# FFN stage: the down-projection input product and its absolute maximum, rebuilt on fused multiply-and-reduce instructions with a scratch tile

A Trainium2 kernel in raw Bass, reviewed for correctness before it was run.

## The reference

~~~python
import numpy as np
import jax
import jax.numpy as jnp
def _softmax(x, axis=-1):
    return jax.nn.softmax(x, axis=axis)
def _gelu(x):
    return jax.nn.gelu(x, approximate=True)
def _silu(x):
    return jax.nn.silu(x)
def _sigmoid(x):
    return jax.nn.sigmoid(x)
def _layernorm(x, axis=-1, eps=1e-05):
    m = jnp.mean(x, axis=axis, keepdims=True)
    v = jnp.var(x, axis=axis, keepdims=True)
    return (x - m) / jnp.sqrt(v + eps)
def _scatter_add(tgt, idx, src, axis=0):
    return tgt.at[idx].add(src)
def _segment_sum(src, seg, n):
    return jax.ops.segment_sum(src, seg, n)
kernel_name = 'mk_flamingo_gated_d1_seqx_r4_252bfd'
def setup_inputs(seed: int=0):
    np.random.seed(seed)
    _w = jnp.asarray
    def _rec_inputs():
        import jax
        import jax.numpy as jnp
        _rk = jax.random.key(seed)
        x = -0.000125 + 0.9999 * jax.random.normal(jax.random.fold_in(_rk, 1), (16, 128, 256), jnp.float32)
        _lenS = 128 - jax.random.randint(jax.random.fold_in(_rk, 7), (16,), 0, max(1, 128 // 4) + 1, jnp.int32)
        _lenS2 = 128 - jax.random.randint(jax.random.fold_in(_rk, 8), (16,), 0, max(1, 128 // 4) + 1, jnp.int32)
        _ctx_2048P = jax.random.normal(jax.random.fold_in(_rk, 11), (16, 16, 512), jnp.float32)
        _ctx_2048c = jax.random.dirichlet(jax.random.fold_in(_rk, 511), 0.3 * jnp.ones((16,), jnp.float32), (16, 128))
        _ctx_2048t = jnp.einsum('bsk,bkd->bsd', _ctx_2048c, _ctx_2048P)
        _ctx_2048t = _ctx_2048t * jax.lax.rsqrt(jnp.mean(jnp.square(_ctx_2048t)) + 1e-12) * 0.953939
        ctx_2048 = -1.39393e-06 + 0.999914 * (_ctx_2048t + 0.3 * jax.random.normal(jax.random.fold_in(_rk, 611), (16, 128, 512), jnp.float32))
        _g = jax.random.normal(jax.random.fold_in(_rk, 9001), (2, 1), jnp.float32)
        _g = jnp.sign(_g) * jnp.maximum(jnp.abs(_g), 1.0) + (_g == 0) * 1.0
        g_xattn = _g[0]
        g_ffn = _g[1]
        return (x, ctx_2048, g_xattn, g_ffn)
    x, ctx_2048, g_xattn, g_ffn = _rec_inputs()
    def _L0_xattn_setup():
        import jax, jax.numpy as jnp
        import numpy as np
        B, N, DIM = (8, 1024, 256)
        M, CTX = (64, 512)
        HEADS, DH = (16, 64)
        INNER = HEADS * DH
        EPS = 1e-06
        def _split_heads(t):
            b, n, _ = t.shape
            return t.reshape(b, n, HEADS, DH).transpose(0, 2, 1, 3)
        key = jax.random.key(seed)
        ks = jax.random.split(key, 6)
        x = jax.random.normal(ks[0], (B, N, DIM), dtype=jnp.float32)
        context = jax.random.normal(ks[1], (B, M, CTX), dtype=jnp.float32)
        Wq = jax.random.normal(ks[2], (DIM, INNER), dtype=jnp.float32) / np.sqrt(DIM)
        Wkv = jax.random.normal(ks[3], (CTX, 2 * INNER), dtype=jnp.float32) / np.sqrt(CTX)
        null_kv = jax.random.normal(ks[4], (2, DH), dtype=jnp.float32) / np.sqrt(2.0)
        Wout = jax.random.normal(ks[5], (INNER, DIM), dtype=jnp.float32) / np.sqrt(INNER)
        ln_scale = jnp.ones((DIM,), dtype=jnp.float32)
        ln_bias = jnp.zeros((DIM,), dtype=jnp.float32)
        return {'x': x, 'context': context, 'Wq': Wq, 'Wkv': Wkv, 'null_kv': null_kv, 'Wout': Wout, 'ln_scale': ln_scale, 'ln_bias': ln_bias}
    _L0_xattn_all = _L0_xattn_setup()
    _L0_xattn_in = {k: v for k, v in _L0_xattn_all.items() if k in ('Wq', 'Wkv', 'null_kv', 'Wout', 'ln_scale', 'ln_bias')}
    del _L0_xattn_all
    def _L0_ffn_setup():
        import jax, jax.numpy as jnp
        import numpy as np
        BLOCK = 32
        W_BITS = 4
        ACT_BITS = 16
        def act_qdq(x):
            qmax = 2.0 ** (ACT_BITS - 1) - 1.0
            scale = jnp.maximum(jnp.max(jnp.abs(x)) / qmax, 1e-12)
            return jnp.clip(jnp.round(x / scale), -qmax - 1.0, qmax) * scale
        def fixed_qdq_u16(x):
            scale = 1.0 / 65536.0
            return jnp.clip(jnp.round(x / scale), 0.0, 65535.0) * scale
        def lpbq_dequant(w):
            O, I = w.shape
            qmax = 2.0 ** (W_BITS - 1) - 1.0
            wb = w.reshape(O, I // BLOCK, BLOCK)
            s = jnp.maximum(jnp.max(jnp.abs(wb), axis=-1, keepdims=True) / qmax, 1e-12)
            wq = jnp.clip(jnp.round(wb / s), -qmax - 1.0, qmax) * s
            return wq.reshape(O, I)
        key = jax.random.key(seed)
        k1, k2, k3, k4 = jax.random.split(key, 4)
        B, S, H, I = (2, 1024, 256, 768)
        x = jax.random.normal(k1, (B, S, H), jnp.float32)
        w_gate = jax.random.normal(k2, (I, H), jnp.float32) * 0.02
        w_up = jax.random.normal(k3, (I, H), jnp.float32) * 0.02
        w_down = jax.random.normal(k4, (H, I), jnp.float32) * 0.02
        return {'x': x, 'w_gate': w_gate, 'w_up': w_up, 'w_down': w_down}
    _L0_ffn_all = _L0_ffn_setup()
    _L0_ffn_in = {k: v for k, v in _L0_ffn_all.items() if k in ('w_gate', 'w_up', 'w_down')}
    del _L0_ffn_all
    return {'x': x, 'ctx_2048': ctx_2048, 'g_xattn': g_xattn, 'g_ffn': g_ffn, 'L0_xattn_Wq': _L0_xattn_in['Wq'], 'L0_xattn_Wkv': _L0_xattn_in['Wkv'], 'L0_xattn_null_kv': _L0_xattn_in['null_kv'], 'L0_xattn_Wout': _L0_xattn_in['Wout'], 'L0_xattn_ln_scale': _L0_xattn_in['ln_scale'], 'L0_xattn_ln_bias': _L0_xattn_in['ln_bias'], 'L0_ffn_w_gate': _L0_ffn_in['w_gate'], 'L0_ffn_w_up': _L0_ffn_in['w_up'], 'L0_ffn_w_down': _L0_ffn_in['w_down']}
def reference(x, ctx_2048, g_xattn, g_ffn, L0_xattn_Wq, L0_xattn_Wkv, L0_xattn_null_kv, L0_xattn_Wout, L0_xattn_ln_scale, L0_xattn_ln_bias, L0_ffn_w_gate, L0_ffn_w_up, L0_ffn_w_down):
    import jax
    import jax.numpy as jnp
    def _L0_xattn_ref(x, context, Wq, Wkv, null_kv, Wout, ln_scale, ln_bias):
        import jax, jax.numpy as jnp
        import numpy as np
        B, N, DIM = (8, 1024, 256)
        M, CTX = (64, 512)
        HEADS, DH = (16, 64)
        INNER = HEADS * DH
        EPS = 1e-06
        def _split_heads(t):
            b, n, _ = t.shape
            return t.reshape(b, n, HEADS, DH).transpose(0, 2, 1, 3)
        scale = DH ** (-0.5)
        b = x.shape[0]
        q = _split_heads(jnp.einsum('bnd,df->bnf', x, Wq))
        kv = jnp.einsum('bmc,cf->bmf', context, Wkv)
        k, v = jnp.split(kv, 2, axis=-1)
        k, v = (_split_heads(k), _split_heads(v))
        nk = jnp.broadcast_to(null_kv[0], (b, HEADS, 1, DH))
        nv = jnp.broadcast_to(null_kv[1], (b, HEADS, 1, DH))
        k = jnp.concatenate((nk, k), axis=-2)
        v = jnp.concatenate((nv, v), axis=-2)
        q = q * scale
        sim = jnp.einsum('bhid,bhjd->bhij', q, k)
        attn = jax.nn.softmax(sim, axis=-1)
        out = jnp.einsum('bhij,bhjd->bhid', attn, v)
        out = out.transpose(0, 2, 1, 3).reshape(b, -1, INNER)
        out = jnp.einsum('bnf,fd->bnd', out, Wout)
        mu = jnp.mean(out, axis=-1, keepdims=True)
        var = jnp.var(out, axis=-1, keepdims=True)
        out = (out - mu) * jax.lax.rsqrt(var + EPS) * ln_scale + ln_bias
        return out
    def _L0_ffn_ref(x, w_gate, w_up, w_down):
        import jax, jax.numpy as jnp
        import numpy as np
        BLOCK = 32
        W_BITS = 4
        ACT_BITS = 16
        def act_qdq(x):
            qmax = 2.0 ** (ACT_BITS - 1) - 1.0
            scale = jnp.maximum(jnp.max(jnp.abs(x)) / qmax, 1e-12)
            return jnp.clip(jnp.round(x / scale), -qmax - 1.0, qmax) * scale
        def fixed_qdq_u16(x):
            scale = 1.0 / 65536.0
            return jnp.clip(jnp.round(x / scale), 0.0, 65535.0) * scale
        def lpbq_dequant(w):
            O, I = w.shape
            qmax = 2.0 ** (W_BITS - 1) - 1.0
            wb = w.reshape(O, I // BLOCK, BLOCK)
            s = jnp.maximum(jnp.max(jnp.abs(wb), axis=-1, keepdims=True) / qmax, 1e-12)
            wq = jnp.clip(jnp.round(wb / s), -qmax - 1.0, qmax) * s
            return wq.reshape(O, I)
        x = act_qdq(x)
        up = act_qdq(x @ lpbq_dequant(w_up).T)
        gate = act_qdq(x @ lpbq_dequant(w_gate).T)
        sig = fixed_qdq_u16(jax.nn.sigmoid(gate))
        gate = act_qdq(gate * sig)
        o = act_qdq(gate * up)
        return o @ lpbq_dequant(w_down).T
    x = x + jnp.tanh(g_xattn[0]) * _L0_xattn_ref(_layernorm(x, axis=-1), ctx_2048, L0_xattn_Wq, L0_xattn_Wkv, L0_xattn_null_kv, L0_xattn_Wout, L0_xattn_ln_scale, L0_xattn_ln_bias)
    x = x + jnp.tanh(g_ffn[0]) * _L0_ffn_ref(_layernorm(x, axis=-1), L0_ffn_w_gate, L0_ffn_w_up, L0_ffn_w_down)
    return x
_drawn_inputs = setup_inputs
def setup_inputs(seed=0):
    import zlib
    import numpy as np
    out = dict(_drawn_inputs(seed))
    spreads = {'L0_xattn_ln_scale': (1.0, 0.2), 'L0_xattn_ln_bias': (0.0, 0.1)}
    factors = {'L0_xattn_null_kv': 5.376}
    for name, (base, spread) in spreads.items():
        noise = np.random.default_rng([zlib.crc32(name.encode()), seed]).standard_normal(out[name].shape)
        drawn = base * np.exp(spread * noise) if base else spread * noise
        out[name] = jnp.asarray(drawn.astype(out[name].dtype))
    for name, factor in factors.items():
        out[name] = (out[name] * factor).astype(out[name].dtype)
    return out
~~~

## The kernel before

This version passed the check below.

Parts that the change does not touch are left out, as marked.

~~~python
from contextlib import ExitStack
import concourse.bass as bass
from concourse import mybir
ALU = mybir.AluOpType
ACT = mybir.ActivationFunctionType
AX = mybir.AxisListType
F32 = mybir.dt.float32
F32R = mybir.dt.float32r
I16 = mybir.dt.int16
U16 = mybir.dt.uint16
I32 = mybir.dt.int32
P = 128
EPS_LN = 1e-5
EPS_OUT = 1e-6
QMAX = 32767.0
WMAX = 7.0
WBLOCK = 32
MIN_SCALE = 1e-12
RSQRT_MAGIC = 1597463007.0
NEWTON = 3
TERMS = ((0, 0), (0, 1), (1, 0))
def wait(engine, sem, value):
# ... lines 23 to 39 left out
def gated_cross_attention_ffn(nc, x, ctx, g_xattn, g_ffn, Wq, Wkv, null_kv, Wout, ln_scale, ln_bias,
                              w_gate, w_up, w_down, out):
    B, S, D = x.shape
    C = ctx.shape[1] * ctx.shape[2]
    INNER = Wq.shape[1]
    DH = null_kv.shape[1]
    HEADS = INNER // DH
    I = w_gate.shape[0]
    GB = 2
    NG = B // GB
    TG = GB * S
    KD, KC, KF = D // P, C // P, INNER // P
    NS = KF
    KI = I // P
    NT = B * S // P
    QW = S + 2
    NK = S + 1
    NBK = I * D // P // WBLOCK
    SCALE = float(DH) ** -0.5
    PRO = (["X", "q0", "q2", "q4", "q6", "k0", "k2", "k4", "k6"] +
           ["V00", "V10", "V01", "V11", "X", "W"])
    PRO_BEFORE = {2: 1, 4: 1, 5: 1, 6: 2, 7: 1, 8: 1, 9: 1}
    PLAN = ([["Q0"], ["Q1"], ["Q2"], ["Q3"], ["Q4"], ["Q5", "V00"], ["Q6", "V10"], ["Q7", "X"]],
            ["V01", "null", "V11", "C", "W"])
    PLAN_PENULT = ([["Q0"], ["Q1"], ["Q2"], ["Q3"], ["Q4"], ["V00"], ["Q5"], ["Q6"]], ["null", "V10", "W"])
    PLAN_FINAL = ([["V01"], ["V11"], ["Q7", "F0"], ["F1"], ["F2"], ["F3"], ["F4"], ["F5", "F6"]],
                  ["null", "F7", "F8", "W"])
    BODY, PENULT, FINAL = ([u for step in steps + [tail] for u in step if u not in ("null", "C")]
                           for steps, tail in (PLAN, PLAN_PENULT, PLAN_FINAL))
    LOOPED = NG - 2
# ... lines 70 to 95 left out
            return (units(g)[1] + pos) % 2
        return (len(PRO) + pos) % 2
    def feeds(g):
        return not isinstance(g, int) or g < LOOPED
    x_t = x.rearrange("b s d -> s b d")
    out_t = out.rearrange("b s d -> s b d")
    x2_dram = nc.dram_tensor("x2_scratch", (B, S, D), F32, kind="Internal").ap()
    x2_t = x2_dram.rearrange("b s d -> s b d")
    keep, att, ffn = ExitStack(), ExitStack(), ExitStack()
    with keep:
        stack = [keep]
        def sb(name, shape, dt=F32):
            return stack[0].enter_context(nc.sbuf_tensor(name, shape, dt))
        def sem(name):
            return keep.enter_context(nc.semaphore(name))
        ident = sb("ident", [P, P])
        ones = sb("ones", [1, P])
        gates = sb("gates", [P, 2])
        mean_var = sb("mean_var", [P, NT, 2])
        x2_max = sb("x2_max", [P, NT])
        x2_min = sb("x2_min", [P, NT])
        pause = sb("pause", [P, 1])
        spare = sb("spare", [P, 1])
        small = sb("small", [P, 32])
        stack[0] = att
        wv = [sb(f"wv{i}", [P, KC, INNER], F32R) for i in range(2)]
        craw = sb("craw", [P, KC, TG])
        wk = [sb(f"wk{i}", [P, KC, INNER], F32R) for i in range(2)]
        wq = [sb(f"wq{i}", [P, KD, INNER], F32R) for i in range(2)]
        wout = [sb(f"wout{i}", [P, KF, D], F32R) for i in range(2)]
        fraw = sb("fraw", [P, 3, NBK, WBLOCK])
        fint = sb("fint", [P, NBK, WBLOCK], I16)
        fs = sb("fs", [P, 2, NBK])
        qk = sb("qk", [P, NS, 2 * GB, QW])
        v = sb("v", [P, GB, NS, P])
        xnT = [sb(f"xnT{i}", [P, KD, TG], F32R) for i in range(2)]
        ctxT = [sb(f"ctxT{i}", [P, KC, TG], F32R) for i in range(2)]
        wnull = [sb(f"wnull{i}", [HEADS, D], F32R) for i in range(2)]
        nullT = [sb(f"nullT{i}", [HEADS, TG], F32R) for i in range(2)]
        gs = sb("gs", [P, D])
        gb = sb("gb", [P, D])
        nmax = sb("nmax", [P, 2, 4])
        rowsum = sb("rowsum", [P, 2, 4])
        rinv = sb("rinv", [P, 2, 4])
        pnull = sb("pnull", [P, GB, HEADS])
        bn = sb("bn", [P, 4, 6])
        mv = sb("mv", [P, 4, 2])
        rs = sb("rs", [P, 8, 2])
        xa = sb("xa", [P, GB, D])
        xr = sb("xr", [P, GB, D])
        y = sb("y", [P, GB, D])
        late = ExitStack()
        stack[0] = late
        probs = sb("probs", [P, 2, 4, QW])
        pT = sb("pT", [P, 2, 4, P])
        oT = [sb(f"oT{i}", [P, KF, TG], F32R) for i in range(2)]
        late.close()
        stack[0] = late = ExitStack()
        NST = 7
        STW = 1024
        stage = sb("stage", [P, NST, STW])
        nkw = sb("nkw", [P, NS * GB, 2])
        nvm = sb("nvm", [P, KF, HEADS])
        nvr = [sb(f"nvr{i}", [P, KF, HEADS], F32R) for i in range(2)]
        ncol = sb("ncol", [P, 2])
        late.close()
        att.close()
        CH = 1024
        NCH = KI * B * S // CH
        HC = CH // 2
        GS = 6
        stack[0] = ffn
        early = ExitStack()
        stack[0] = early
        wg = [sb(f"wg{i}", [P, KD, I], F32R) for i in range(2)]
        wu = [sb(f"wu{i}", [P, KD, I], F32R) for i in range(2)]
        early.close()
        stack[0] = ffn
        oI = [sb("oI0", [P, 2, KI, 512], F32R)]
        wd = [sb(f"wd{i}", [P, KI, D], F32R) for i in range(2)]
        early = ExitStack()
        stack[0] = early
        x2all = sb("x2all", [P, NT, D])
        early.close()
        stack[0] = ffn
        up = sb("up", [P, KI, B * S])
        early = ExitStack()
        stack[0] = early
        oI.append(sb("oI1", [P, 2, KI, 512], F32R))
        early.close()
        early = ExitStack()
        stack[0] = early
        oI1_place = sb("oI1_place", [P, 2, KI, 512])
        xlast = sb("xlast", [P, 2, 2, D])
        early.close()
        stack[0] = ffn
        xT = [sb(f"xT{i}", [P, KD, B * S], F32R) for i in range(2)]
        gate = sb("gate", [P, KI, B * S])
        tgi = sb("tgi", [P, GS, HC], I16)
        tsi = sb("tsi", [P, GS, HC], U16)
        tui = sb("tui", [P, 4, CH], I16)
        early = ExitStack()
        stack[0] = early
        tsg = sb("tsg", [P, 4, HC])
        early.close()
        stack[0] = ffn
        tpi = sb("tpi", [P, 4, CH], I16)
        xi = sb("xi", [P, 2, 2, D], I16)
        early = ExitStack()
        stack[0] = early
        xf = sb("xf", [P, 2, 2, D])
        early.close()
        stack[0] = ffn
        yout = sb("yout", [P, 2, 2, D])
        xres = sb("xres", [P, 2, 2, D])
        fa = sb("fa", [P, 4, NT])
        rs3 = sb("rs3", [P, 4, NT])
        amax = sb("amax", [P, 4, 2 * 4 * KI])
        ffn.close()
        bank = [keep.enter_context(nc.psum_tensor(f"bank{i}", [P, 512], F32)) for i in range(8)]
        score_bank = [[bank[0], bank[1]], [bank[2], bank[3]]]
        pt_bank, pv_bank = bank[4], bank[5]
        unit_bank = [bank[6], bank[7]]
        stage_in = [sem(f"stage_in{i}") for i in range(NST)]
        wsplit_hi, wsplit_lo = sem("wsplit_hi"), sem("wsplit_lo")
        const_in, const_ready, null_ready = sem("const_in"), sem("const_ready"), sem("null_ready")
        ident_ready, ident_zero, tanh_done = sem("ident_ready"), sem("ident_zero"), sem("tanh_done")
        ctx_hi, ctx_lo = sem("ctx_hi"), sem("ctx_lo")
        x_in, ctx_in, xres_in, x2_out = sem("x_in"), sem("ctx_in"), sem("xres_in"), sem("x2_out")
        xn_ready = sem("xn_ready")
        unit_done, unit_hi, unit_lo, w_free = sem("unit_done"), sem("unit_hi"), sem("unit_lo"), sem("w_free")
        scores_done, max_done, exp_done = sem("scores_done"), sem("max_done"), sem("exp_done")
        rinv_done, norm_done, pnull_done = sem("rinv_done"), sem("norm_done"), sem("pnull_done")
        pt_done, pt_copied, null_hi = sem("pt_done"), sem("pt_copied"), sem("null_hi")
        pv_done, ot_hi, ot_lo = sem("pv_done"), sem("ot_hi"), sem("ot_lo")
        ln1_chain, ln2_chain, ln3_chain = sem("ln1_chain"), sem("ln2_chain"), sem("ln3_chain")
        prep_chain, fchain = sem("prep_chain"), sem("fchain")
        xgb_ready, x2_ready, x2_stats = sem("xgb_ready"), sem("x2_ready"), sem("x2_stats")
        fraw_in = [sem(f"fraw_in{i}") for i in range(3)]
        fint_ready, fw_ready = sem("fint_ready"), sem("fw_ready")
        gm_t, gm_1, gm_b, scale_ready = sem("gm_t"), sem("gm_1"), sem("gm_b"), sem("scale_ready")
        x2all_in, xaffine, xi_first, xi_ready = sem("x2all_in"), sem("xaffine"), sem("xi_first"), sem("xi_ready")
        xf_ready, xt_done, xt_hi, xt_lo = sem("xf_ready"), sem("xt_done"), sem("xt_hi"), sem("xt_lo")
        gu_done, gu_out, gu_max = sem("gu_done"), sem("gu_out"), sem("gu_max")
        gi_ready, sg_ready, si_ready, p_ready = sem("gi_ready"), sem("sg_ready"), sem("si_ready"), sem("p_ready")
        pi_scalar, pi_pool, ui_ready = sem("pi_scalar"), sem("pi_pool"), sem("ui_ready")
        o_made, o_max, oi_ready = sem("o_made"), sem("o_max"), sem("oi_ready")
        oh_ready, ol_ready = sem("oh_ready"), sem("ol_ready")
        down_done, fin_scaled, y_ready, y_last = sem("down_done"), sem("fin_scaled"), sem("y_ready"), sem("y_last")
        xres_ld = [sem(f"xres_ld{i}") for i in range(2)]
        y_out = [sem(f"y_out{i}") for i in range(2)]
        y_out_last, xlast_in = sem("y_out_last"), sem("xlast_in")
        block = keep.enter_context(nc.Block())
        wq_r = Wq.rearrange("(k p) f -> p k f", p=P)
        wkv_r = Wkv.rearrange("(k p) f -> p k f", p=P)
        wout_r = Wout.rearrange("(k p) f -> p k f", p=P)
        pieces = [([w[:, k, :] for w in wq], wq_r[:, k, :], SCALE, None) for k in range(KD)]
        pieces += [([w[:, k, :] for w in wk], wkv_r[:, k, 0:INNER], 1.0, None) for k in range(KC)]
        pieces += [([w[:, k, :] for w in wv], wkv_r[:, k, INNER:], 1.0, None) for k in range(KC)]
        pieces += [([w[:, 4 * j:4 * j + 4, :] for w in wout], wout_r[:, 4 * j:4 * j + 4, :], 1.0, 4) for j in range(2)]
        NPC = len(pieces)
        READY_Q, READY_K, READY_V = KD, KD + KC, KD + 2 * KC
        def stage_view(i, fold):
            s = stage[:, i % NST, :]
            return s if fold is None else s.rearrange("p (a b) -> p a b", a=fold)
        fw_r = [w.rearrange("(j p) h -> p j h", p=P) for w in (w_gate, w_up, w_down)]
        def unit_view(kind, hl):
            if kind[0] == "Q":
                return qk[:, int(kind[1]), :, 0:S]
            if kind[0] in "qk":
                c, a = int(kind[1]), GB * "qk".index(kind[0])
                return qk[:, c:c + 2, a:a + GB, 0:S]
            if kind[0] == "V":
                b, h = int(kind[1]), int(kind[2])
                return v[:, b, 4 * h:4 * h + 4, :].rearrange("p c d -> p (c d)")
            if kind == "X":
                return xnT[hl][:, :, :]
            i = int(kind[1])
            m, r = i // 3, i % 3
            if m < 2:
                return (wg, wu)[m][hl][:, :, 2 * r * P:(2 * r + 2) * P]
            return wd[hl][:, 2 * r:2 * r + 2, :]
        def unit_psum(kind, bk):
            if kind[0] == "Q":
                return bk[:, :].rearrange("p (a s) -> p a s", s=S)
            if kind[0] in "qk":
                return bk[:, :].rearrange("p (c a s) -> p c a s", c=2, s=S)
            if kind[0] == "V":
                return bk[:, :]
            return bk[:, :].rearrange("p (a s) -> p a s", s=2 * P)
        def gate_piece(n):
            return gate[:, n % KI, n // KI * HC:(n // KI + 1) * HC]
        def by_vector(q):
            return q % 6 == 5
        def pool_made(q):
            return sum(not by_vector(i) for i in range(q + 1))
        def rounded_by_scalar(q):
            return q % 3 != 0
        def up_chunk(q):
            return up[:, :, :].rearrange("p j t -> p (j t)")[:, q * CH:(q + 1) * CH]
        def rounded(engine, q):
            engine.wait_ge(ui_ready, q + 1)
            if rounded_by_scalar(q):
                engine.wait_ge(pi_scalar, sum(rounded_by_scalar(i) for i in range(q + 1)))
            else:
                engine.wait_ge(pi_pool, q // 3 + 1)
        def up_piece(n):
            return up[:, n % KI, n // KI * HC:(n // KI + 1) * HC]
        def oint(n):
            return tui[:, 2 + n % 4 // 2, n % 2 * HC:(n % 2 + 1) * HC]
        @block.sync
        def _(sp):
            sp.dma_start(xa[:, :, :], x_t[:, 0:GB, :]).then_inc(x_in, 16)
            for i, (_, src, _, fold) in enumerate(pieces):
                if i >= NST:
                    sp.wait_ge(wsplit_lo, i - NST + 1)
                sp.dma_start(stage_view(i, fold), src).then_inc(stage_in[i % NST], 16)
                if i == READY_Q - 1:
                    sp.dma_start(craw[:, :, :], ctx[0, :, :, :]).then_inc(ctx_in, 16)
                if i == 6:
                    sp.wait_ge(unit_done, 1)
                    sp.dma_start(xa[:, :, :], x_t[:, GB:2 * GB, :]).then_inc(x_in, 16)
                if i == 7:
                    sp.wait_ge(ctx_lo, 1)
                    sp.dma_start(craw[:, :, :], ctx[1, :, :, :]).then_inc(ctx_in, 16)
            for m in range(3):
                sp.dma_start(fraw[:, m, :, :].rearrange("p n w -> p (n w)").rearrange(
                    "p (j h) -> p j h", j=(KI, KI, 2)[m]), fw_r[m]).then_inc(fraw_in[m], 16)
            def group_dma(g):
                if feeds(g):
                    sp.wait_ge(unit_done, g * len(BODY) + len(PRO) - 1)
                    sp.dma_start(xa[:, :, :], x_t[:, bass.ds((g + 2) * GB, GB), :]).then_inc(x_in, 16)
                    sp.wait_ge(ctx_lo, g + 2)
                    sp.dma_start(craw[:, :, :], ctx[bass.ds(g + 2, 1), :, :, :].rearrange(
                        "o p k t -> p (o k) t")).then_inc(ctx_in, 16)
                if not (isinstance(g, int) and g == 0):
                    sp.wait_ge(x2_ready, g)
                    sp.dma_start(x2_t[:, bass.ds((g - 1) * GB, GB), :], y[:, :, :]).then_inc(x2_out, 16)
                sp.dma_start(xr[:, :, :], x_t[:, bass.ds(g * GB, GB), :]).then_inc(xres_in, 16)
            group_dma(0)
            with sp.Fori(1, LOOPED) as g:
                group_dma(g)
# ... lines 338 to 367 left out
        def _(pe):
# ... lines 369 to 461 left out
            def scores(g, c):
# ... lines 463 to 465 left out
                for b in range(GB):
                    for h in range(2):
                        rows = slice(h * DH, (h + 1) * DH)
                        last = mm(score_bank[c % 2][h][:, b * QW:b * QW + QW], qk[rows, c, b, 0:S],
                                  qk[rows, c, GB + b, 0:QW], start=True, stop=True)
                last.then_inc(scores_done, 1)
            def prob_transposes(g, c):
# ... lines 473 to 483 left out
            def values(g, c):
                wait(pe, pt_copied, g * (NS + 1) + c + 1)
                wait(pe, ot_lo, g * NS + c)
                for b in range(GB):
                    for h in range(2):
                        rows = slice(h * DH, (h + 1) * DH)
                        last = mm(pv_bank[rows, b * S:(b + 1) * S], v[:, b, c, rows],
                                  pT[:, c % 2, 2 * h + b, :], start=True, stop=True)
                last.then_inc(pv_done, 1)
            for pos in range(len(PRO)):
# ... lines 494 to 523 left out
            def global_max(n):
                pe.wait_ge(gm_t, 2 * n + 1)
                nc.tensor.transpose(bank[0][0:1, 0:P], small[:, 0:1], ident[:, :]).then_inc(gm_1, 1)
                pe.wait_ge(gm_t, 2 * n + 2)
                mm(bank[1][:, 0:1], ones[:, :], small[0:1, 1:2], start=True, stop=True).then_inc(gm_b, 1)
            def x_transposes(t):
                pe.wait_ge(xf_ready, t + 1)
# ... lines 531 to 576 left out
        def _(act):
            act_copy = ACT.Copy
            def high(dst, src, scale=1.0):
                return nc.scalar.activation(dst, src, act_copy, scale=scale)
            def split(g, pos):
                seq, first = units(g)
# ... lines 583 to 661 left out
            def x_float(t):
                act.wait_ge(xi_ready if t else xi_first, max(t, 1))
                if t >= 2:
                    act.wait_ge(xt_done, t - 1)
# ... lines 666 to 696 left out
            def sigmoid(q):
# ... lines 698 to 703 left out
                nc.scalar.activation(tsg[:, q % 4, 0:n], tgi[:, q % GS, 0:n], ACT.Sigmoid,
                                     scale=small[:, 10:11]).then_inc(sg_ready, 1)
            for q in range(4):
                gu(1, q)
# ... lines 708 to 711 left out
            def up_integers(q):
                if q >= 4:
                    act.wait_ge(o_made, q - 3)
                nc.scalar.activation(tui[:, q % 4, :], up_chunk(q), act_copy, scale=small[:, 12:13]).then_inc(ui_ready, 1)
            act.wait_ge(scale_ready, 2)
            for q in range(4):
                up_integers(q)
            act.wait_ge(scale_ready, 3)
            for q in range(NCH):
                if rounded_by_scalar(q):
                    if q >= 4:
                        act.wait_ge(o_made, q - 3)
                    nc.scalar.activation(tpi[:, q % 4, :], gate_c[:, q * CH:(q + 1) * CH], act_copy,
                                         scale=small[:, 16:17]).then_inc(pi_scalar, 1)
                if q >= 4:
                    up_integers(q)
# ... lines 728 to 735 left out
            for n in range(4 * KI):
                act.wait_ge(oi_ready, n + 1)
                tg, j = n // KI, n % KI
                if tg >= 2 and j == 0:
# ... lines 740 to 746 left out
        def _(dve):
            V = nc.vector
# ... lines 749 to 766 left out
            NRS = 2 + 3 * NEWTON
# ... lines 768 to 851 left out
            def x2_range(g, src):
                V.tensor_reduce(x2_max[:, bass.ds(g * GB, GB)], src, AX.X, ALU.max)
                V.tensor_reduce(x2_min[:, bass.ds(g * GB, GB)], src, AX.X, ALU.min).then_inc(x2_stats, 1)
            def maxima(g, c):
                dve.wait_ge(scores_done, g * NS + c + 1)
                for h in range(2):
                    last = V.tensor_reduce(nmax[:, c % 2, 2 * h:2 * h + 2],
                                           score_bank[c % 2][h][:, 0:GB * QW].rearrange(
                                               "p (b s) -> p b s", b=GB)[:, :, 0:NK],
                                           AX.X, ALU.max, negate=True)
                last.then_inc(max_done, 1)
            def inverse_sums(g, c):
# ... lines 864 to 875 left out
            def weight_scales(m):
                dve.wait_ge(fraw_in[m], 16)
                wait(dve, fw_ready, m)
                w = fraw[:, m, :, :]
                V.tensor_reduce(fs[:, 0, :], w, AX.X, ALU.max, apply_absolute_value=True).then_inc(fchain, 1)
                dve.wait_ge(fchain, 3 * m + 1)
                V.tensor_scalar(fs[:, 0, :], fs[:, 0, :], 1.0 / WMAX, MIN_SCALE, ALU.mult, ALU.max).then_inc(fchain, 1)
                dve.wait_ge(fchain, 3 * m + 2)
                V.reciprocal(fs[:, 1, :], fs[:, 0, :]).then_inc(fchain, 1)
# ... lines 885 to 1013 left out
            def link(ins):
                fc[0] += 1
                ins.then_inc(fchain, 1)
                dve.wait_ge(fchain, fc[0])
            def s1(i):
                return small[:, i:i + 1]
            def global_max(n):
                dve.wait_ge(gm_1, n + 1)
                V.reduce_max(small[0:1, 1:2], bank[0][0:1, 0:P], AX.X).then_inc(gm_t, 1)
                dve.wait_ge(gm_b, n + 1)
            dve.wait_ge(x2_stats, 2 * NG)
            r = [rs3[:, i, :] for i in range(3)]
            rsqrt_start(link, mean_var[:, :, 1], r, EPS_LN)
            rsqrt_end(link, r)
            link(V.tensor_tensor(fa[:, 0, :], x2_max[:, :], mean_var[:, :, 0], ALU.subtract))
            link(V.tensor_tensor(fa[:, 1, :], mean_var[:, :, 0], x2_min[:, :], ALU.subtract))
            link(V.tensor_tensor(fa[:, 0, :], fa[:, 0, :], fa[:, 1, :], ALU.max))
            link(V.tensor_tensor(fa[:, 0, :], fa[:, 0, :], rs3[:, 0, :], ALU.mult))
            V.reduce_max(s1(0), fa[:, 0, :], AX.X).then_inc(gm_t, 1)
            global_max(0)
            link(V.tensor_scalar(s1(4), bank[1][:, 0:1], 1.0 / QMAX, MIN_SCALE, ALU.mult, ALU.max))
            link(V.reciprocal(s1(5), s1(4)))
            link(V.tensor_scalar(fa[:, 2, :], rs3[:, 0, :], s1(5), None, ALU.mult))
            link(V.scalar_tensor_tensor(out=fa[:, 3, :], in0=mean_var[:, :, 0], scalar=-1.0, in1=fa[:, 2, :],
                                        op0=ALU.mult, op1=ALU.mult))
            V.memset(pause[:, :], 0.0).then_inc(xaffine, 1)
            dve.wait_ge(x2all_in, 16)
            for b in range(2):
                last = V.tensor_scalar(xi[:, 0, b, :], x2all[:, b, :], fa[:, 2, b:b + 1], fa[:, 3, b:b + 1],
                                       ALU.mult, ALU.add)
            last.then_inc(xi_first, 1)
            def x_low(t):
                dve.wait_ge(xt_hi, t + 1)
                low(xT[1][:, :, t * TG:(t + 1) * TG], unit_bank[t % 2][:, :].rearrange("p (k s) -> p k s", k=KD),
                    xT[0][:, :, t * TG:(t + 1) * TG]).then_inc(xt_lo, 1)
            def gu_maximum(m, n):
                tg, j = n // KI, n % KI
                q = m * 4 * KI + n
                dve.wait_ge(gu_out, q + 1)
                src = (gate, up)[m][:, j, tg * 512:(tg + 1) * 512]
                if m == 0:
                    V.tensor_reduce(amax[:, 0, n:n + 1], src, AX.X, ALU.max)
                    return V.tensor_reduce(amax[:, 0, 4 * KI + n:4 * KI + n + 1], src, AX.X, ALU.min, negate=True)
                return V.tensor_reduce(amax[:, 1, n:n + 1], src, AX.X, ALU.max, apply_absolute_value=True)
            def scale_column(src):
                V.reduce_max(s1(0), src, AX.X).then_inc(gm_t, 1)
            def scale_row(n):
                dve.wait_ge(gm_1, n + 1)
                V.reduce_max(small[0:1, 1:2], bank[0][0:1, 0:P], AX.X).then_inc(gm_t, 1)
            def scale_values(n, factor_q, s, r, factor):
                dve.wait_ge(gm_b, n + 1)
                link(V.tensor_scalar(s1(s), bank[1][:, 0:1], factor_q, MIN_SCALE, ALU.mult, ALU.max))
                link(V.reciprocal(s1(3), s1(s)))
                V.tensor_scalar(s1(r), s1(3), factor, None, ALU.mult).then_inc(scale_ready, 1)
            def scale(n, src, factor_q, s, r, factor):
                scale_column(src)
                scale_row(n)
                scale_values(n, factor_q, s, r, factor)
            link(V.tensor_scalar(s1(7), s1(4), 1.0 / QMAX, None, ALU.mult))
            for t in range(2):
                x_low(t)
            for n in range(4 * KI):
                last = gu_maximum(0, n)
                if n in (1, 3):
                    x_low(2 + n // 2)
                if n in (KI - 1, 2 * KI - 1):
                    x_low(4 + 2 * (n // KI))
                    x_low(5 + 2 * (n // KI))
            link(last)
            link(V.reduce_max(s1(6), amax[:, 0, 0:4 * KI], AX.X))
            scale(1, amax[:, 0, :], s1(7), 10, 11, s1(4))
            link(V.tensor_scalar(s1(14), s1(10), 1.0 / 65536.0, None, ALU.mult))
            link(V.tensor_scalar(s1(8), s1(14), 1.0 / QMAX, None, ALU.mult))
            gate_c = gate[:, :, :].rearrange("p j t -> p (j t)")
            up_c = up[:, :, :].rearrange("p j t -> p (j t)")
            ahead = 5
            for q in range(ahead):
                gu_maximum(1, q).then_inc(gu_max, 1)
            for q in range(4 * KI):
                if by_vector(q):
                    dve.wait_ge(sg_ready, q + 1)
                    link(V.tensor_scalar(tsi[:, q % GS, :], tsg[:, q % 4, :], 65536.0, None, ALU.mult))
                else:
                    dve.wait_ge(si_ready, pool_made(q))
                V.tensor_tensor_reduce(gate_piece(q), tgi[:, q % GS, :], tsi[:, q % GS, :], -1.0, 0.0,
                                       ALU.mult, ALU.max, amax[:, 2, q:q + 1]).then_inc(p_ready, 1)
                if q + ahead < 4 * KI:
                    gu_maximum(1, q + ahead).then_inc(gu_max, 1)
                if q == 4 * KI - 4:
                    dve.wait_ge(gu_max, 4 * KI)
                    scale_column(amax[:, 1, 0:4 * KI])
                if q == 4 * KI - 3:
                    scale_row(2)
                if q == 4 * KI - 2:
                    scale_values(2, s1(7), 13, 12, s1(4))
            dve.wait_ge(si_ready, pool_made(4 * KI))
            V.tensor_tensor(amax[:, 2, 4 * KI:4 * KI + 1], tgi[:, 4 * KI % GS, 0:1], tsi[:, 4 * KI % GS, 0:1],
                            ALU.mult).then_inc(p_ready, 1)
            dve.wait_ge(p_ready, 4 * KI + 1)
            scale(3, amax[:, 2, 0:4 * KI + 1], s1(8), 15, 16, s1(14))
            link(V.tensor_scalar(s1(17), s1(15), s1(13), None, ALU.mult))
            link(V.tensor_scalar(s1(9), s1(17), 1.0 / QMAX, None, ALU.mult))
            link(V.tensor_scalar(s1(22), s1(17), -1.0, None, ALU.mult))
            def product_maximum(q):
                dve.wait_ge(o_made, q + 1)
                return V.tensor_reduce(amax[:, 3, q:q + 1], up_chunk(q), AX.X, ALU.max, apply_absolute_value=True)
            for q in range(NCH):
                rounded(dve, q)
                V.tensor_tensor(up_chunk(q), tpi[:, q % 4, :], tui[:, q % 4, :], ALU.mult).then_inc(o_made, 1)
                if q:
                    product_maximum(q - 1).then_inc(o_max, 1)
            product_maximum(NCH - 1).then_inc(o_max, 1)
            dve.wait_ge(o_max, NCH)
            scale(4, amax[:, 3, 0:NCH], s1(9), 18, 19, s1(22))
            V.tensor_scalar(s1(20), s1(18), gates[:, 1:2], None, ALU.mult).then_inc(scale_ready, 1)
            dve.wait_ge(scale_ready, 5)
            def o_integers(n):
                wait(dve, ol_ready, n - 3)
                V.tensor_scalar(oint(n), up_piece(n), s1(19), None, ALU.mult).then_inc(oi_ready, 1)
            for n in range(2):
                o_integers(n)
            for n in range(4 * KI):
                tg, j = n // KI, n % KI
                if n + 2 < 4 * KI:
                    o_integers(n + 2)
                dve.wait_ge(oh_ready, n + 1)
                low(oI[1][:, tg % 2, j, :], oint(n), oI[0][:, tg % 2, j, :]).then_inc(ol_ready, 1)
            for t in range(6, 8):
                dve.wait_ge(down_done, 2 * t + 2)
                dve.wait_ge(xlast_in, 16)
                for b in range(2):
                    last = V.scalar_tensor_tensor(out=xlast[:, t % 2, b, :], in0=bank[(2 * t + b) % 8][:, 0:D],
                                                  scalar=s1(20), in1=xlast[:, t % 2, b, :], op0=ALU.mult, op1=ALU.add)
                last.then_inc(y_last, 1)
        @block.gpsimd
        def _(pool):
            G = nc.gpsimd
            row = lambda a: a.rearrange("(o n) -> o n", o=1)
            G.memset(ident[:, :], 0.0).then_inc(ident_zero, 1)
            pool.wait_ge(ident_zero, 1)
            G.affine_select(out=ident[:, :], in_=ident[:, :], compare_op=ALU.not_equal, fill=1.0, base=0,
                            pattern=[[-1, P]], channel_multiplier=1).then_inc(ident_ready, 1)
            pool.dma_start(gates[:, 0:1], row(g_xattn).to_broadcast([P, 1])).then_inc(const_in, 16)
            pool.dma_start(gates[:, 1:2], row(g_ffn).to_broadcast([P, 1])).then_inc(const_in, 16)
            pool.dma_start(gs[:, :], row(ln_scale).to_broadcast([P, D])).then_inc(const_in, 16)
            pool.dma_start(gb[:, :], row(ln_bias).to_broadcast([P, D])).then_inc(const_in, 16)
            with nc.allow_non_contiguous_dma(reason="one null key and value, 128 numbers"):
                for h in range(2):
                    pool.dma_start(ncol[h * DH:(h + 1) * DH, :], null_kv.rearrange("t d -> d t")).then_inc(const_in, 16)
            def normalise(g, c):
                pool.wait_ge(rinv_done, g * NS + c + 1)
                G.tensor_tensor(probs[:, c % 2, :, 0:S], probs[:, c % 2, :, 0:S],
                                rinv[:, c % 2, :].rearrange("p (u o) -> p u o", o=1).to_broadcast([P, 4, S]),
                                ALU.mult).then_inc(norm_done, 1)
                if c == 0 and not (isinstance(g, int) and g == 0):
                    wait(pool, pt_done, g * (NS + 1))
                G.tensor_tensor(pnull[:, :, 2 * c:2 * c + 2].rearrange("p b h -> p h b"),
                                probs[:, c % 2, :, S].rearrange("p (h b) -> p h b", h=2),
                                rinv[:, c % 2, :].rearrange("p (h b) -> p h b", h=2), ALU.mult).then_inc(pnull_done, 1)
            normalise(0, 0)
            pool.wait_ge(const_ready, 1)
            def group(g):
                for c in range(1, NS):
                    if c == 6:
                        pool.wait_ge(xres_in, 16 * (g + 1))
                        G.tensor_tensor(xr[:, :, :], xr[:, :, :],
                                        gb[:, :].rearrange("p (o d) -> p o d", o=1).to_broadcast([P, GB, D]),
                                        ALU.add).then_inc(xgb_ready, 1)
                    normalise(g, c)
                if not (isinstance(g, int) and g == NG - 1):
                    normalise(g + 1, 0)
            group(0)
            with pool.Fori(1, LOOPED) as g:
                group(g)
            group(NG - 2)
            group(NG - 1)
            pool.wait_ge(xaffine, 1)
            pool.wait_ge(x2all_in, 16)
            for t in range(1, NT // 2):
                if t >= 2:
                    pool.wait_ge(xf_ready, t - 1)
                for b in range(2):
                    n = 2 * t + b
                    last = G.tensor_scalar(xi[:, t % 2, b, :], x2all[:, n, :], fa[:, 2, n:n + 1], fa[:, 3, n:n + 1],
                                           ALU.mult, ALU.add)
                last.then_inc(xi_ready, 1)
            gate_c = gate[:, :, :].rearrange("p j t -> p (j t)")
            up_c = up[:, :, :].rearrange("p j t -> p (j t)")
            pool.wait_ge(scale_ready, 1)
            def gate_integers(q):
                if q >= GS:
                    pool.wait_ge(p_ready, q - GS + 1)
                n, src = (HC, gate_piece(q)) if q < 4 * KI else (1, small[:, 6:7])
                G.tensor_scalar(tgi[:, q % GS, 0:n], src, small[:, 11:12], 1.0, ALU.mult,
                                ALU.mult).then_inc(gi_ready, 1)
            def sigmoid_integers(q):
                n = HC if q < 4 * KI else 1
                pool.wait_ge(sg_ready, q + 1)
                G.tensor_scalar(tsi[:, q % GS, 0:n], tsg[:, q % 4, 0:n], 65536.0, 1.0, ALU.mult,
                                ALU.mult).then_inc(si_ready, 1)
            for q in range(4):
                gate_integers(q)
            for q in range(4 * KI + 1):
                if not by_vector(q):
                    sigmoid_integers(q)
                if q + 4 <= 4 * KI:
                    gate_integers(q + 4)
            pool.wait_ge(scale_ready, 3)
            for q in range(0, NCH, 3):
                if q >= 4:
                    pool.wait_ge(o_made, q - 3)
                G.tensor_scalar(tpi[:, q % 4, :], gate_c[:, q * CH:(q + 1) * CH], small[:, 16:17], 1.0,
                                ALU.mult, ALU.mult).then_inc(pi_pool, 1)
            def finish(t):
# ... lines 1228 to 1233 left out
_INS = ['x', 'ctx_2048', 'g_xattn', 'g_ffn', 'L0_xattn_Wq', 'L0_xattn_Wkv', 'L0_xattn_null_kv', 'L0_xattn_Wout',
        'L0_xattn_ln_scale', 'L0_xattn_ln_bias', 'L0_ffn_w_gate', 'L0_ffn_w_up', 'L0_ffn_w_down']
def kernel(**inputs):
# ... lines 1237 to 1242 left out
    for name in _INS:
# ... lines 1244 to 1250 left out
        args.append(nc.dram_tensor(f"in_{name}", a.shape, _mybir.dt.from_np(a.dtype), kind="ExternalInput").ap())
    shape = arrays["in_x"].shape
    args.append(nc.dram_tensor("out_0", shape, _mybir.dt.float32, kind="ExternalOutput").ap())
# ... lines 1254 to 1256 left out
~~~

## The change

The FFN multiplies the rounded gate and up integers, writes the product over `up`, and needs the product's largest magnitude for the next quantisation scale. The change drops the separate absolute-maximum reduction, which had to wait for each product to land. It issues two fused multiply-and-max instructions per chunk instead: one with factor -1.0 into a scratch tile, one with factor 1.0 into `up`. The scratch reuses the bytes of the transposed activations, which are dead by then, and the final scale reduces over both sets of maxima.

~~~diff
--- before.py
+++ after.py
@@ -187,8 +187,12 @@
         stack[0] = early
         oI1_place = sb("oI1_place", [P, 2, KI, 512])
         xlast = sb("xlast", [P, 2, 2, D])
         early.close()
+        early = ExitStack()
+        stack[0] = early
+        negated = sb("negated", [P, CH])
+        early.close()
         stack[0] = ffn
         xT = [sb(f"xT{i}", [P, KD, B * S], F32R) for i in range(2)]
         gate = sb("gate", [P, KI, B * S])
         tgi = sb("tgi", [P, GS, HC], I16)
@@ -238,9 +242,9 @@
         xf_ready, xt_done, xt_hi, xt_lo = sem("xf_ready"), sem("xt_done"), sem("xt_hi"), sem("xt_lo")
         gu_done, gu_out, gu_max = sem("gu_done"), sem("gu_out"), sem("gu_max")
         gi_ready, sg_ready, si_ready, p_ready = sem("gi_ready"), sem("sg_ready"), sem("si_ready"), sem("p_ready")
         pi_scalar, pi_pool, ui_ready = sem("pi_scalar"), sem("pi_pool"), sem("ui_ready")
-        o_made, o_max, oi_ready = sem("o_made"), sem("o_max"), sem("oi_ready")
+        o_made, oi_ready = sem("o_made"), sem("oi_ready")
         oh_ready, ol_ready = sem("oh_ready"), sem("ol_ready")
         down_done, fin_scaled, y_ready, y_last = sem("down_done"), sem("fin_scaled"), sem("y_ready"), sem("y_last")
         xres_ld = [sem(f"xres_ld{i}") for i in range(2)]
         y_out = [sem(f"y_out{i}") for i in range(2)]
@@ -1113,19 +1117,16 @@
             scale(3, amax[:, 2, 0:4 * KI + 1], s1(8), 15, 16, s1(14))
             link(V.tensor_scalar(s1(17), s1(15), s1(13), None, ALU.mult))
             link(V.tensor_scalar(s1(9), s1(17), 1.0 / QMAX, None, ALU.mult))
             link(V.tensor_scalar(s1(22), s1(17), -1.0, None, ALU.mult))
-            def product_maximum(q):
-                dve.wait_ge(o_made, q + 1)
-                return V.tensor_reduce(amax[:, 3, q:q + 1], up_chunk(q), AX.X, ALU.max, apply_absolute_value=True)
             for q in range(NCH):
                 rounded(dve, q)
-                V.tensor_tensor(up_chunk(q), tpi[:, q % 4, :], tui[:, q % 4, :], ALU.mult).then_inc(o_made, 1)
-                if q:
-                    product_maximum(q - 1).then_inc(o_max, 1)
-            product_maximum(NCH - 1).then_inc(o_max, 1)
-            dve.wait_ge(o_max, NCH)
-            scale(4, amax[:, 3, 0:NCH], s1(9), 18, 19, s1(22))
+                V.tensor_tensor_reduce(negated[:, :], tpi[:, q % 4, :], tui[:, q % 4, :], -1.0, 0.0, ALU.mult, ALU.max,
+                                       amax[:, 3, NCH + q:NCH + q + 1])
+                V.tensor_tensor_reduce(up_chunk(q), tpi[:, q % 4, :], tui[:, q % 4, :], 1.0, 0.0, ALU.mult, ALU.max,
+                                       amax[:, 3, q:q + 1]).then_inc(o_made, 1)
+            dve.wait_ge(o_made, NCH)
+            scale(4, amax[:, 3, 0:2 * NCH], s1(9), 18, 19, s1(22))
             V.tensor_scalar(s1(20), s1(18), gates[:, 1:2], None, ALU.mult).then_inc(scale_ready, 1)
             dve.wait_ge(scale_ready, 5)
             def o_integers(n):
                 wait(dve, ol_ready, n - 3)
~~~

## The check

The check is the build for the chip, then a run in the instruction-level simulator with its race detector on. The run must end, and the outputs must be finite and agree with the reference within bounds. The ways it can end:

A. it passes
B. a data race: two accesses to the same memory (SBUF, PSUM or DRAM) that nothing orders, a PSUM bank conflict among them
C. a semaphore race: a wait that different increments can meet, or an increment or clear that is not ordered with a wait and can change what the wait sees
D. deadlock or hang: instructions wait on each other for ever, whether the build finds the cycle, the simulator stops, or the run times out
E. NaN or inf turns up in an output or on the way
F. wrong values: finite, but they differ from the reference by more than the check allows
G. a read of memory that was never written or still holds another tile's data, or an access out of bounds
H. the build refuses the kernel: no space, an operand or instruction that the hardware rules do not allow, or a check of the builder such as low-precision accumulation
I. the chip stops the program with an error

## The review, before the run

**Sizes.** KI = 6 and B·S = 2048, so NCH = 6·2048/1024 = 12. `amax` is `[P, 4, 48]`. Row 3 now uses columns 0..11 for the positive maxima and 12..23 for the negated ones. All 24 columns of `amax[:, 3, 0:2 * NCH]` are written before they are read. Safe.

**Numerics.** The larger of max(p, 0) and max(-p, 0) is max|p|. The -1.0 and 1.0 factors are exact, and `up_chunk(q)` keeps its earlier value and sign, so `s1(22)` stays right. int16 inputs with an fp32 output and an accumulator column already occur in the gate loop's `tensor_tensor_reduce`. Safe.

**Placement of `negated`.** It opens and closes at the address just after `up`, so it takes 4 KiB over `xT[0][:, 0, 0:1024]` and `oI[1][:, 0, 0:2, :]`. `xlast` starts 24 KiB further on and is not touched. Nothing grows, because `xT` claims the same bytes next.

- *Earlier users.* TensorE reads `xT[0]` for the gate and up products. Vector has waited `gu_out` up to 2·24 = 48 through `gu_maximum(1, 23)`, downstream of those matmuls. Vector's own `x_low` reads lie before many `link` waits. Safe.
- *Later users.* `low(oI[1]...)` writes there only after `dve.wait_ge(o_made, NCH)`. The twelfth `o_made` increment comes from an instruction behind the last write of `negated`. Safe.

**`tpi` and `tui` rings.** Scalar and Pool refill slot q%4 after `o_made >= q-3`. That increment sits on the second multiply of chunk q-4, and the first multiply precedes it in the same queue. Both reads are covered.

**Counts.** `o_made` still rises once per chunk, to 12. The wait of 12 before `scale(4, ...)` also covers the accumulator columns. `o_max` is gone from the shown Vector code; a use in an omitted line would fail the build, but it had no other evident purpose. The `gm_t`, `gm_1`, `gm_b` and `scale_ready` sequences are unchanged. No PSUM traffic is added.

**Least trusted: reuse of the single `negated` tile inside the loop.** All twelve trips write the same 4 KiB, and nothing reads it. The write of trip q carries no increment of its own. Before trip q+1 writes the same bytes, Vector waits only in `rounded(dve, q + 1)`, which waits on `ui_ready` and on `pi_scalar` or `pi_pool`.

For q+1 = 1, 2, 3 the integers are made without waiting on any product. From q+1 = 4 on, Scalar's `up_integers(q + 1)` waits `o_made >= q-2`, which proves only chunks up to q-3 complete. So no semaphore orders `negated` of trip 0 before `negated` of trip 1, nor any adjacent pair. Only Vector's queue order does.

Vector is strictly FIFO, so the final bytes would be harmless. The question is whether the detector accepts queue order for two writes. The Trainium skill (VectorE: DVE Perf Modes) says the drain between Vector operations does not make a same-engine read-after-write safe; it does not settle write-after-write.

The kernel's own habits lean towards needing a wait. `o_integers` has `wait(dve, ol_ready, n - 3)`. Scalar's read of that slot is already covered by the earlier `oh_ready` wait, so this wait guards only Vector's own earlier read. `weight_scales` likewise waits `fw_ready` before overwriting `fs`. A discipline that orders Vector against itself there is absent for `negated`. Two scratch tiles with a wait on `o_made` at q-1, or a wait on `o_made` at q before the first multiply, would close it.

If the detector lets one engine's in-order writes pass, nothing else here fails.

Chances: A 0.39, B 0.52, C 0.02, D 0.01, E 0.01, F 0.02, G 0.01, H 0.02, I 0.00

Forecast: B.

## The result

The version failed with a data race.

~~~text
RaceCondition: Single-core race (core 0)
WRITE(negated) without proper synchronization with prior op WRITE(negated) which is DVE instruction #956, but this WRITE is only synchronized with DVE instructions through #955.
Prior Instruction I-4699 : DVE TENSOR_TENSOR_REDUCE_MULT_MAX wait:S[pi_pool]>=1 out=[dt.float32@negated_set:[[1024, 128], [1, 1024]], dt.float32@amax_set+156:[[192, 128], [1, 1]]] in=[dt.int16@tpi_set:[[4096, 128], [1, 1024]], dt.int16@tui_set:[[4096, 128], [1, 1024]], 0, -1] isa_opcode=174 verify=True op_name=TENSOR_TENSOR_REDUCE_MULT_MAX rd1_en=True subdim=0 shape=CustomDveShape.TTSS imm2=0.0 row=1 perf_max=0 stateful=False 
Current Instruction I-4703 : DVE TENSOR_TENSOR_REDUCE_MULT_MAX wait:S[pi_scalar]>=1 out=[dt.float32@negated_set:[[1024, 128], [1, 1024]], dt.float32@amax_set+157:[[192, 128], [1, 1]]] in=[dt.int16@tpi_set+1024:[[4096, 128], [1, 1024]], dt.int16@tui_set+1024:[[4096, 128], [1, 1024]], 0, -1] isa_opcode=174 verify=True op_name=TENSOR_TENSOR_REDUCE_MULT_MAX rd1_en=True subdim=0 shape=CustomDveShape.TTSS imm2=0.0 row=1 perf_max=0 stateful=False 
~~~

## The repair

A later version passed the same check. Against the failing version:

~~~diff
--- before.py
+++ after.py
@@ -184,19 +184,19 @@
         oI.append(sb("oI1", [P, 2, KI, 512], F32R))
         early.close()
         early = ExitStack()
         stack[0] = early
         oI1_place = sb("oI1_place", [P, 2, KI, 512])
         xlast = sb("xlast", [P, 2, 2, D])
         early.close()
         early = ExitStack()
         stack[0] = early
-        negated = sb("negated", [P, CH])
+        negated = sb("negated", [P, 2, CH])
         early.close()
         stack[0] = ffn
         xT = [sb(f"xT{i}", [P, KD, B * S], F32R) for i in range(2)]
         gate = sb("gate", [P, KI, B * S])
         tgi = sb("tgi", [P, GS, HC], I16)
         tsi = sb("tsi", [P, GS, HC], U16)
         tui = sb("tui", [P, 4, CH], I16)
         early = ExitStack()
         stack[0] = early
@@ -1114,19 +1114,20 @@
             V.tensor_tensor(amax[:, 2, 4 * KI:4 * KI + 1], tgi[:, 4 * KI % GS, 0:1], tsi[:, 4 * KI % GS, 0:1],
                             ALU.mult).then_inc(p_ready, 1)
             dve.wait_ge(p_ready, 4 * KI + 1)
             scale(3, amax[:, 2, 0:4 * KI + 1], s1(8), 15, 16, s1(14))
             link(V.tensor_scalar(s1(17), s1(15), s1(13), None, ALU.mult))
             link(V.tensor_scalar(s1(9), s1(17), 1.0 / QMAX, None, ALU.mult))
             link(V.tensor_scalar(s1(22), s1(17), -1.0, None, ALU.mult))
             for q in range(NCH):
                 rounded(dve, q)
-                V.tensor_tensor_reduce(negated[:, :], tpi[:, q % 4, :], tui[:, q % 4, :], -1.0, 0.0, ALU.mult, ALU.max,
+                wait(dve, o_made, q - 1)
+                V.tensor_tensor_reduce(negated[:, q % 2, :], tpi[:, q % 4, :], tui[:, q % 4, :], -1.0, 0.0, ALU.mult, ALU.max,
                                        amax[:, 3, NCH + q:NCH + q + 1])
                 V.tensor_tensor_reduce(up_chunk(q), tpi[:, q % 4, :], tui[:, q % 4, :], 1.0, 0.0, ALU.mult, ALU.max,
                                        amax[:, 3, q:q + 1]).then_inc(o_made, 1)
             dve.wait_ge(o_made, NCH)
             scale(4, amax[:, 3, 0:2 * NCH], s1(9), 18, 19, s1(22))
             V.tensor_scalar(s1(20), s1(18), gates[:, 1:2], None, ALU.mult).then_inc(scale_ready, 1)
             dve.wait_ge(scale_ready, 5)
             def o_integers(n):
                 wait(dve, ol_ready, n - 3)
~~~

## Which parts matter

Each of these was run through the same check:

- only the part of the repair at lines 193 to 193 (from `negated = sb("negated", [P, CH])`) of the failing version: was refused by the build ("AssertionError: custom_op TENSOR_TENSOR_REDUCE_MULT_MAX: free size mismatch: AP[0] has 1024 elements per partition, AP[1] has 2048 elements per partition /   line 1255, in kernel: gated_cross_attention_ffn(nc, *args) /   line 750, in gated_cross_attention_ffn: @block.vector")
- only the part of the repair at lines 1123 to 1123 (from `V.tensor_tensor_reduce(negated[:, :], tpi[:, q % 4, :], tui[:, q % 4, `) of the failing version: was refused by the build ("IndexError: too many indices for AP: access pattern is 2-dimensional, but 3 were indexed /   line 1256, in kernel: gated_cross_attention_ffn(nc, *args) /   line 750, in gated_cross_attention_ffn: @block.vector")

## Why

**The fault.** `negated = sb("negated", [P, CH])` is one tile, and all twelve trips of `for q in range(NCH)` write the whole of it. The write `V.tensor_tensor_reduce(negated[:, :], ...)` carries no increment. Nothing between the write of trip q and the write of trip q+1 makes Vector wait for the earlier one to complete.

**How the message comes about.** Row 3 of `amax` starts at 3 · 48 = 144, and NCH is 12. Trip 0 therefore puts its negated maximum at column 144 + 12 + 0 = 156 and trip 1 at 157. The prior instruction has `amax_set+156` and the current one `amax_set+157`, so the pair is trip 0 against trip 1. The waits agree:

- For q = 0, `rounded_by_scalar` is false, so `rounded` waits `pi_pool >= 1`.
- For q = 1 it is true, so `rounded` waits `pi_scalar >= 1`.

The last Vector self-wait before the loop is the `link` around `s1(22)`, which waits on `fchain` for that instruction. The next Vector data instruction is the first write of `negated`. This matches "only synchronized with DVE instructions through #955" and a prior write numbered #956.

In trip 1, `rounded(dve, 1)` waits for integers that Scalar made. `up_integers(1)` and the Scalar rounding for q = 1 wait for `o_made` only when `q >= 4`, so neither says anything about trip 0. Queue order alone separates the two writes, and the checker does not count that as synchronisation.

The earlier kernel had no such tile. Its products went to a different `up_chunk(q)` each trip. In the failing version those chunks and the accumulator columns are still distinct.

**The repair.** The tile becomes `[P, 2, CH]`, the write goes to `negated[:, q % 2, :]`, and `wait(dve, o_made, q - 1)` comes before it. Trip q overwrites the slot of trip q-2. `o_made >= q - 1` means that the increments of trips 0 to q-2 have arrived. The increment of trip q-2 is on its second multiply, behind the write of `negated` in the same queue. The full repair passed, so the checker accepts that increment as covering the earlier write.

The larger tile takes 8 KiB per partition. It stays inside the 24 KiB of `oI1_place` and so clear of `xlast`. The order against the later `oI[1]` writes still comes from `dve.wait_ge(o_made, NCH)`.

**What the runs of parts decide.** Neither hunk builds alone: the tile alone gives a free size mismatch, and the loop hunk alone gives too many indices. They show that the hunks belong together. They do not separate the wait from the second slot, because the wait and the slot index `q % 2` are both in the loop hunk.

By counting, neither this wait nor the second slot is enough alone (not run):

- With one slot, a wait for q-1 leaves trip q-1 uncovered.
- With two slots and no wait, trip 2 would overwrite trip 0's slot with nothing proving trip 0 complete.

One slot with a wait on `o_made` at q should also order the writes, at the price of Vector waiting for each chunk to finish (not run).

**Cure or silence.** The wait is a real completion order, so it cures the unordered writes. The overwritten data is never read, so no output value depended on it. No line of the repair is unrelated.

## On a chip

Probably only the checker objects: no shown line reads `negated`, the accumulator columns differ per trip, and the later `oI[1]` writes follow `dve.wait_ge(o_made, NCH)`, so either order of the scratch writes leaves the same results. This rests on the code. No chip run is shown, and the Trainium skill's VectorE page measures same-engine read-after-write without a semaphore, not write-after-write.

## The review in hindsight

The forecast was right, and so was the place. The deciding step was "So no semaphore orders `negated` of trip 0 before `negated` of trip 1, nor any adjacent pair." It came from listing the waits that Vector executes between the two writes and following `ui_ready`, `pi_scalar` and `pi_pool` back to their producers. The tool reported exactly the first such pair. The first remedy it proposed, two scratch tiles with a wait on `o_made` at q-1, is the repair that passed.

The one question left open was whether the detector accepts queue order for two writes of one engine. The run answers that it does not.

One supporting point was weaker than stated. `wait(dve, fw_ready, m)` was offered as Vector ordered against itself, but the increment of `fw_ready` is not in the printed lines. The `o_integers` example carries that argument better.

## What to carry to other kernels

A scratch tile that nobody reads still needs its writes ordered: this checker reported two writes by the same engine to the same bytes, one trip apart, with only queue order between them. When a change replaces an instruction with one that has a mandatory throwaway output inside a loop, ask which wait covers the previous trip's write. Count it against the number of slots: with n slots, trip q needs a wait for an increment that proves trip q-n complete, or an explicit drain. Here that increment sat on the next Vector instruction of the same queue, and the checker accepted it; an increment on a nop, or on a later DMA, with no covering wait or explicit drain before it, would not be such a proof.
